# A change to a kernel

A Trainium2 kernel in raw Bass. Each change is traced through the code before it is run; then its result is given, and at the end why.

## The inputs

From the reference program:

~~~python
kernel_name = 'mk_early_fusion_d1_tok_img768_r4_c4f79b'
~~~

The reference program's inputs, by name, type and shape:

~~~text
x: float32 [4, 3, 96, 96]
txt: float32 [4, 512, 192]
L0_tok_curve: int32 [256, 2]
L0_tok_proj_w: float32 [192, 3]
L0_tok_proj_b: float32 [192]
L0_attn_Wq: float32 [192, 768]
L0_attn_Wk: float32 [192, 768]
L0_attn_Wv: float32 [192, 384]
L0_attn_Wg: float32 [192, 384]
L0_attn_Wo: float32 [384, 192]
L0_attn_gn_weight: float32 [384]
L0_attn_gn_bias: float32 [384]
L0_ffn_P: float32 [8, 192, 16]
L0_ffn_C: float32 [8, 64, 16]
L0_ffn_W1: float32 [8, 64, 16, 32]
L0_ffn_b1: float32 [8, 64, 32]
L0_ffn_W2: float32 [8, 64, 32, 16]
L0_ffn_b2: float32 [8, 64, 16]
L0_ffn_G1: float32 [128, 64]
L0_ffn_g1b: float32 [64]
L0_ffn_G2: float32 [64, 192]
L0_ffn_g2b: float32 [192]
~~~

## The kernel

This version passes the check below. Parts that the changes do not touch are left out, as marked.

~~~python
from contextlib import ExitStack
import concourse.bass as bass
from concourse import mybir
F32 = mybir.dt.float32
BF16 = mybir.dt.bfloat16
I32 = mybir.dt.int32
ALU = mybir.AluOpType
ACT = mybir.ActivationFunctionType
AXX = mybir.AxisListType.X
P = 128
B, CIN, IMG = 4, 3, 96
NPATCH, TXT, D = 256, 512, 192
D2 = D - P
T = NPATCH + TXT
CH = T // P
TILES = B * CH
PAIRS = TILES // 2
H, DQK, DV = 6, 128, 64
QK = H * DQK
HV = H * DV
VP = HV // P
S, R, M, TOPK, HID, GH = 8, 16, 64, 4, 32, 64
BLK = 512
NBLK = B * T // BLK
# ... lines 25 to 34 stand in the diff
def ds(start, size):
    return bass.ds(start, size)
def fused_layer(nc, t):
    out = t["out"]
# ... lines 39 to 45 stand in the diff
        def sb(name, shape, dt=F32):
            return alloc(ctx, name, shape, dt)
# ... lines 48 to 50 left out
        ident = sb("ident", [P, P])
        act_carrier = sb("act_carrier", [P, 1])
# ... lines 53 to 57 left out
        lns = sb("lns", [P, 4, TILES + 2])
        with ExitStack() as region:
# ... lines 60 to 68 stand in the diff
            taken = alloc(region, "taken", [P, S, M])
            wn = alloc(region, "wn", [P, S, M])
        gap = ctx.enter_context(nc.sbuf_tensor("region_one", [P, 2 * TILES * VP * P], F32))
        with ExitStack() as region:
# ... lines 73 to 99 left out
            pixT = alloc(region, "pixT", [B * CIN + 1, 2, P])
            wblk = alloc(region, "wblk", [B * CIN + 1, B * D])
# ... lines 102 to 108 stand in the diff
        g1 = sb("g1", [P, 2, GH])
        g1b = sb("g1b", [GH, 1])
        g2 = sb("g2", [GH + 1, D])
        uT = sb("uT", [GH + 1, BLK])
        wo = sb("wo", [P, VP, D])
        gnw = sb("gnw", [P, VP])
        gnb = sb("gnb", [P, VP])
        gmv = sb("gmv", [P, B, VP, 2])
# ... lines 117 to 136 stand in the diff
        def bank(n, a=0, b=512, p0=0, p1=P):
            return ps[p0:p1, n * 512 + a:n * 512 + b]
        block = ctx.enter_context(nc.Block())
        names = ("ld_img ld_text ld_attn ld_late ld_w1 ld_scr st_w1 st_z hot seen picked_s pix_t pixt_s img image "
                 "st1 ln_var ln_std xn_d xn_t xn_e "
                 "q0 q1 k0 k1 v0 v1 g0 g1s rq0 rq1 rk0 rk1 ve0 ve1 ge0 ge1 aq0 aq1 ak0 ak1 tq0 tq1 tk0 tk1 "
# ... lines 143 to 159 stand in the diff
            sp.dma_start(curve_n[:, :, :], t["curve"].rearrange("(n p) c -> p n c", p=P)).then_inc(s["ld_img"], 16)
            sp.dma_start(iota_p[:, :], t["iota_p"]).then_inc(s["ld_img"], 16)
# ... lines 162 to 165 left out
            sp.dma_start(ident[:, :], t["ident"]).then_inc(s["ld_img"], 16)
            for b in range(B):
                first = 12 * (b // 2) + 4 + b % 2
# ... lines 169 to 184 left out
            for dst, src in ((gnw[:, :], t["gnw"]), (gnb[:, :], t["gnb"]),
# ... lines 186 to 189 left out
                sp.dma_start(dst, src).then_inc(s["ld_late"], 16)
            sp.wait_ge(s["st_w1"], 96)
            for n, k in enumerate((0, 1, 0, 2, 0, 1)):
                sp.dma_start(w1st[R * n:R * n + R, :, :],
                             w1_parts[k].rearrange("(s r) n -> r s n", r=R)).then_inc(s["ld_scr"], 16)
            for k in range(3):
                sp.dma_start(w1st[96 + k:97 + k, :, :],
# ... lines 197 to 256 stand in the diff
            pe.wait_ge(s["ld_img"], 16 * 7)
            pe.wait_ge(s["hot"], 1)
            for n in range(2):
                for k in range(3):
                    mm = pe.matmul(bank(3 * n + k, 0, 384), row_hot[:, n * P:n * P + P],
# ... lines 262 to 264 left out
            for n in range(2):
                mm = pe.transpose(bank(6, n * P, n * P + P, 0, B * CIN + 1), pix[:, n, :], ident[:, :])
# ... lines 267 to 373 left out
            with pe.Fori(0, NBLK) as k:
                for x in range(4):
                    pe.wait_ge(s["yg_d"], k * 4 + x + 1)
                    pe.wait_ge(s["res"], LENT + k * 4)
                    for g in range(VP):
                        mm = pe.matmul(bank(2 + x, 0, D), yg[:, x, g, :], wo[:, g, :], start=(g == 0), stop=(g == VP - 1))
                    mm.then_inc(s["wo_s"], 1)
            def turn_x2(i):
                pe.wait_ge(s["x2_d"], i + 1)
                pe.wait_ge(s["x2_e"], LENT + i)
                for n in range(4):
                    pe.transpose(bank(4, n * P, n * P + P), x2[:, n, 0:P], ident[:, :])
                    mm = pe.transpose(bank(5, n * P, n * P + P, 0, D2), x2[:, n, P:D], ident[:, :])
                mm.then_inc(s["x2_t"], 1)
            def project_z(i):
                pe.wait_ge(s["x2_e"], LENT + i + 1)
# ... lines 390 to 492 stand in the diff
            act.copy(w1p[:, 0, :], w1f)
            act.copy(b1p[:, 0, :], b1f).then_inc(s["b_hi"], 1)
            act.wait_ge(s["pix_t"], 1)
            act.copy(pixT[:, :, :], bank(6, 0, 2 * P, 0, B * CIN + 1).rearrange("p (n t) -> p n t", n=2)).then_inc(s["pixt_s"], 1)
            act.wait_ge(s["img"], 1)
            for n in range(2):
                for k in range(2):
                    mm = act.copy(h[:, 12 * k + 2 * n:12 * k + 2 * n + 2, :],
# ... lines 501 to 551 left out
            def x2_out(i):
# ... lines 553 to 555 left out
                act.copy(x2T[0:D2, 1, :], bank(5, 0, 512, 0, D2)).then_inc(s["x2_e"], 1)
            def z_out(i):
                act.wait_ge(s["z_s"], LENT + i + 1)
                act.wait_ge(s["st_z"], LENT + 16 * i)
                act.copy(zT[:, ds(i * BLK, BLK)], bank(6))
                act.copy(zp[:, 0, :], bank(6)).then_inc(s["z_hi"], 1)
# ... lines 562 to 616 stand in the diff
            def link(ins):
                links[0] += 1
# ... lines 619 to 657 left out
            dve.tensor_tensor(b1p[:, 2, :], b1f, b1p[:, 1, :], ALU.subtract).then_inc(s["w1_lo"], 1)
# ... lines 659 to 754 left out
            with dve.Fori(0, NBLK) as k:
# ... lines 756 to 763 left out
                    dve.tensor_tensor(hx, bank(2 + x, 0, D), hx, ALU.add).then_inc(s["res"], 1)
                dve.wait_ge(s["res"], LENT + k * 4 + 4)
# ... lines 766 to 768 left out
                ins.then_inc(s["st1"], 1)
            dve.wait_ge(s["st1"], TILES + PAIRS + NBLK)
# ... lines 771 to 778 stand in the diff
                dve.wait_ge(s["x2_t"], LENT + i)
                for n in range(4):
# ... lines 781 to 784 left out
            def z_rest(i):
                dve.wait_ge(s["z_hi"], i + 1)
                dve.wait_ge(s["z_lo"], LENT + i)
                dve.tensor_tensor(zr[:, :], bank(6), zp[:, 0, :], ALU.subtract).then_inc(s["z_r"], 1)
            def z_low(i):
# ... lines 790 to 802 stand in the diff
                if g0 == 0:
                    dve.wait_ge(s["s_copied"], tile + 1)
                    dve.wait_ge(s["p_dist"], LENT + tile)
                    dve.wait_ge(s["p_taken"], LENT + tile)
                    carry_waits()
                for g in range(g0, g1):
                    ins = dve.max(top8[:, g, :], sc[:, g, 0:M])
                if g1 < S:
                    return
                ins.then_inc(s["t_top"], 1)
                dve.wait_ge(s["t_top"], tile * 3 + 1)
                dve.tensor_copy(top4[:, :, :], top8[:, :, 0:TOPK]).then_inc(s["t_top"], 1)
                dve.wait_ge(s["t_top"], tile * 3 + 2)
                dve.memset(top8[:, :, TOPK:8], FILLER).then_inc(s["t_top"], 1)
            def mark(tile, g0, g1):
                if g0 == 0:
                    dve.wait_ge(s["t_top"], tile * 3 + 3)
                    carry_waits()
                for g in range(g0, g1):
                    ins = dve.match_replace(mr[:, g, :], top8[:, g, :], sc[:, g, :], TAKEN)
                if g1 == S:
                    ins.then_inc(s["t_mr"], 1)
            def normaliser(tile):
                dve.wait_ge(s["e_done"], tile + 1)
                dve.wait_ge(s["p_w"], LENT + tile)
                dve.tensor_reduce(norm[:, 0, :], dist[:, S * M:].rearrange("p (s k) -> p s k", k=TOPK), AXX,
                                  ALU.add).then_inc(s["n_done"], 1)
                dve.wait_ge(s["n_done"], LENT + tile * 3 + 1)
                dve.tensor_scalar(norm[:, 0, :], norm[:, 0, :], -TAKEN, None, ALU.mult).then_inc(s["n_done"], 1)
                dve.wait_ge(s["n_done"], LENT + tile * 3 + 2)
                dve.reciprocal(norm[:, 1, :], norm[:, 0, :]).then_inc(s["n_done"], 1)
            x2_make(0)
            dve.memset(zst[96:99, :, :, :], 1.0).then_inc(s["ready"], 1)
# ... lines 836 to 891 stand in the diff
                pool.nop().then_inc(s[n], LENT)
            with pool.Fori(0, PAIRS) as k:
                for x in range(2):
                    for kind, what in enumerate("qk"):
                        n = 2 * x + kind
                        pool.wait_ge(s[f"r{what}{x}"], k + 1)
                        pool.tensor_tensor(t1[:, n, :, :].rearrange("p h d -> p (h d)"),
# ... lines 899 to 905 stand in the diff
                pool.wait_ge(s["s_copied"], tile + 1)
                pool.tensor_tensor(dist[:, 0:S * M].rearrange("p (s m) -> p s m", m=M), sc[:, :, 0:M],
# ... lines 908 to 933 stand in the diff
    return v.rearrange("p (o q d) -> p o q d", o=1, q=1).to_broadcast([v.shape[0], n, m, v.shape[1]])
def _last(v, n):
# ... lines 936 to 944 stand in the diff
    half = DQK // 2
    inv = 1.0 / 10000.0 ** (np.arange(half) / half)
# ... lines 947 to 955 left out
    row = (1 - gamma[:, None] ** (pos[None, :] + 1)) / (1 - gamma[:, None])
# ... lines 957 to 959 left out
    sel = np.zeros((3, 32, 8, 4, HID))
# ... lines 961 to 964 left out
    return {"rope": rope.astype(f), "oscale": osc.astype(f), "vscale": vsc.astype(f),
            "causal": np.triu(np.ones((P, P))).astype(f), "ident": np.eye(P, dtype=f),
            "sel": sel.reshape(96, 2, BLK).astype(f), "halves": halves.astype(f),
            "iota_p": np.arange(P, dtype=f)[:, None], "iota_x": np.tile(np.arange(IMG, dtype=f), (P, 1))}
def layouts(i):
# ... lines 970 to 973 left out
    for b in range(B):
        wblk[CIN * b:CIN * b + CIN, D * b:D * b + D] = g["L0_tok_proj_w"].T
        wblk[B * CIN, D * b:D * b + D] = g["L0_tok_proj_b"]
# ... lines 977 to 987 stand in the diff
        "x": g["x"], "txt": g["txt"], "curve": g["L0_tok_curve"], "wblk": wblk,
        "wcat": np.concatenate([g["L0_attn_Wq"], g["L0_attn_Wk"], g["L0_attn_Wv"], g["L0_attn_Wg"]], 1),
# ... lines 990 to 997 stand in the diff
    import concourse.bacc as bacc
# ... lines 999 to 1010 left out
~~~

## The check

Each version is built for the chip and then run in the instruction-level simulator with its race detector on. The run must end, and the outputs must be finite and agree with the reference within bounds. A version can fail by a data race, a semaphore race, a deadlock, NaN or inf, wrong values, a read of memory that it has not written, or a refusal by the build. The simulator fills memory that was never written with NaN and refuses most reads of bytes that still belong to an earlier tile.

## Change 1, to the kernel above

~~~diff
--- before.py
+++ after.py
@@ -25,10 +25,9 @@
 NIT = NBLK * 4
 LEAD = 5
 LENT = 1
-UNITS = 32
 RING = 16
-AHEAD = 6
-ABANK, WBANK, TURNS = 0, 3, 3
+GROUPS = NIT * 8
+JBANK, TBANK, WBANK, YBANK = 2, 4, 5, 7
 TAKEN = -2.0 ** 100
 FILLER = -2.0 ** 101
 EPS = 1e-5
@@ -39,7 +38,8 @@
     w1_parts = nc.dram_tensor("w1_parts", (3, P, M * HID), BF16, kind="Internal").ap()
     b1_parts = nc.dram_tensor("b1_parts", (3, P, P), BF16, kind="Internal").ap()
     z_parts = nc.dram_tensor("z_parts", (3, P, B * T), BF16, kind="Internal").ap()
-    w_parts = nc.dram_tensor("w_parts", (3, S * M, B * T), BF16, kind="Internal").ap()
+    w_parts = nc.dram_tensor("w_parts", (3, S * M // 2, B * T), BF16, kind="Internal").ap()
+    w_rows = nc.dram_tensor("w_rows", (2, M, NBLK, 2, BLK), F32, kind="Internal").ap()
     with ExitStack() as ctx:
         def alloc(stack, name, shape, dt=F32):
             return stack.enter_context(nc.sbuf_tensor(name, shape, dt))
@@ -60,9 +60,11 @@
             oT = alloc(region, "oT", [P, TILES, VP, P])
             gate = alloc(region, "gate", [P, TILES, VP, P])
         with ExitStack() as region:
-            ysum = alloc(region, "ysum", [P, 13, BLK])
+            ysum = alloc(region, "ysum", [P, 2 * NBLK, BLK])
             zst = alloc(region, "zst", [P, 2, 4, BLK], BF16)
-            wst = alloc(region, "wst", [P, 2, 4, BLK], BF16)
+            wst = alloc(region, "wst", [P, 2, 2, BLK], BF16)
+            wbc = alloc(region, "wbc", [P, 4, 2, BLK])
+            wT_odd = alloc(region, "wT_odd", [P, 4, BLK])
             sc = alloc(region, "sc", [P, S, M + 4])
             mr = alloc(region, "mr", [P, S, M + 4])
             dist = alloc(region, "dist", [P, S * M + S * TOPK])
@@ -102,7 +104,7 @@
         w1st = sb("w1st", [P, S, M * HID], BF16)
         zT = sb("zT", [P, B * T])
         w2cur = sb("w2cur", [P, 8, 4, 32])
-        b2w = sb("b2w", [P, 4, P])
+        b2w = sb("b2w", [P, S, 32])
         sel = sb("sel", [96, 8, P], BF16)
         cblk = sb("cblk", [P, S * M])
         pw = sb("pw", [P, 2, P])
@@ -117,20 +119,19 @@
         gtmp = sb("gtmp", [P, 6, B, VP])
         gscale = sb("gscale", [P, B, VP])
         gbias = sb("gbias", [P, B, VP])
-        yg = sb("yg", [P, 4, VP, P])
-        zcur = sb("zcur", [P, P])
         carrier = sb("carrier", [P, 1])
         top8 = sb("top8", [P, S, 8])
         top4 = sb("top4", [P, S, TOPK])
         norm = sb("norm", [P, 2, S])
-        wp = sb("wp", [P, 3, 4, P], BF16)
-        wr = sb("wr", [P, 4, P])
-        wT = sb("wT", [P, 4, P])
+        wp = sb("wp", [P, 3, 2, P], BF16)
+        wr = sb("wr", [P, 2, P])
+        wT_even = sb("wT_even", [P, 4, BLK])
         with ExitStack() as region:
             zp = alloc(region, "zp", [P, 3, BLK], BF16)
             zr = alloc(region, "zr", [P, BLK])
             x2 = alloc(region, "x2", [P, 4, D])
             x2T = alloc(region, "x2T", [P, 2, BLK])
+            yg = alloc(region, "yg", [P, 4, VP, P])
         ring = sb("ring", [P, RING, BLK])
         del gap
         ps = ctx.enter_context(nc.psum_tensor("ps", [P, 8 * 512], F32))
@@ -143,17 +144,25 @@
                  "eq0 eq1 ek0 ek1 sc0 sc1 m0 m1 st0s st1s o0 o1 oe0 oe1 se0 se1 reset dchain "
                  "gn_in gn_m gn_dev gn_v gn_std gn_done yn yg_d wo_s res "
                  "x2_d x2_t x2_e z_s z_hi z_r z_mid z_lo b_hi b_r b_mid "
-                 "a_full a_free w_full w_free w2_done y_kept zc s_full s_copied t_top t_mr p_dist p_taken e_done "
-                 "n_done p_em p_w t_full hi_done r_done mid_done lo_done w_stored stack w2_lo w2_hi wT_done b2_full y_begun sel_cast "
-                 "ready cleared w1_lo fin_y fin_u fin_g fin_o fin_h stored").split()
+                 "w_stored r_stored zst_ld wst_ld spread w2_lo w2_hi s_full s_copied t_full wT_done "
+                 "t_top t_mr p_dist p_taken e_done n_done p_em p_w hi_done r_done mid_done lo_done sel_cast "
+                 "duo_full duo_gelu duo_w duo_done two_full two_gelu two_done tri_full tri_gelu tri_done "
+                 "second_done y_kept u_full u_done o_full "
+                 "ready w1_lo fin_h stored").split()
         s = {n: sem(n) for n in names}
-        lent = ("oe0 se0 oe1 se1 m0 m1 o0 o1 aq0 aq1 ak0 ak1 x2_e x2_t z_s res wo_s y_begun "
-                "t_mr p_dist p_taken b2_full w_stored st_z fin_o fin_h s_full p_w lo_done t_full p_em n_done w2_done y_kept w_full xn_t z_r z_lo").split()
+        lent = ("oe0 se0 oe1 se1 m0 m1 o0 o1 aq0 aq1 ak0 ak1 x2_e x2_t z_s res wo_s "
+                "t_mr p_dist p_taken st_z p_w lo_done p_em n_done xn_t z_r z_lo").split()
         def attention_over(eng):
             for n in ("oe0", "oe1", "se0", "se1", "ge0", "ge1", "xn_e"):
                 eng.wait_ge(s[n], PAIRS + (n == "xn_e") + LENT * (n in lent))
         def settle(eng):
             eng.wait_ge(s["ready"], 1)
+        def gates_of(tile):
+            blk, col = divmod(tile, 4)
+            return (wT_odd if blk % 2 else wT_even)[:, :, col * P:col * P + P]
+        def place(g):
+            i, n = divmod(g, 8)
+            return i, n, i // 4, (i // 2) % 2, i % 2
         @block.sync
         def _(sp):
             sp.dma_start(curve_bc[:, :, :], _bcast(t["curve"], IMG)).then_inc(s["ld_img"], 16)
@@ -197,60 +206,88 @@
                              b1_parts[k].rearrange("(o s a) n -> o s (a n)", o=1, s=S)).then_inc(s["ld_scr"], 16)
             def store_z(i):
                 sp.wait_ge(s["z_lo"], LENT + i + 1)
-                sp.dma_start(z_parts[:, :, ds(i * BLK, BLK)].rearrange("k p n -> p k n"),
+                sp.dma_start(z_parts[:, :, i * BLK:i * BLK + BLK].rearrange("k p n -> p k n"),
                              zp[:, :, :]).then_inc(s["st_z"], 16)
+            def store_rows(tile):
+                sp.wait_ge(s["wT_done"], tile + 1)
+                blk, col = divmod(tile, 4)
+                for jj in range(2):
+                    sp.dma_start(w_rows[:, :, blk, jj, col * P:col * P + P].rearrange("a m n -> m a n"),
+                                 gates_of(tile)[M * jj:M * jj + M, 1:4:2, :]).then_inc(s["r_stored"], 16)
             def store_gates(tile):
                 sp.wait_ge(s["lo_done"], LENT + tile + 1)
                 for k in range(3):
-                    sp.dma_start(w_parts[k, :, ds(tile * P, P)].rearrange("(g p) n -> p g n", p=P),
+                    sp.dma_start(w_parts[k, :, tile * P:tile * P + P].rearrange("(g p) n -> p g n", p=P),
                                  wp[:, k, :, :]).then_inc(s["w_stored"], 16)
-            def load_stack(i, par, blk, a, kt):
+            def load_z(m):
+                blk, a = divmod(m, 2)
+                if m >= 2:
+                    sp.wait_ge(s["tri_full"], 16 * (m - 1))
                 for n, k in enumerate((0, 0, 1, 0, 2, 1)):
-                    sp.dma_start(zst[R * n:R * n + R, ds(par, 1), :, :].rearrange("p o j n -> p (o j) n"),
-                                 z_parts[k, ds(a * (4 * R), 4 * R), ds(blk * BLK, BLK)]
-                                 .rearrange("(j r) n -> r j n", r=R)).then_inc(s["stack"], 16)
+                    sp.dma_start(zst[R * n:R * n + R, m % 2, :, :],
+                                 z_parts[k, a * (4 * R):a * (4 * R) + 4 * R, blk * BLK:blk * BLK + BLK]
+                                 .rearrange("(j r) n -> r j n", r=R)).then_inc(s["zst_ld"], 16)
+            def load_gates(i):
+                _, _, blk, a, kt = place(8 * i)
+                sp.wait_ge(s["w_stored"], 48 * min(TILES, 4 * blk + 4))
+                if i >= 2:
+                    sp.wait_ge(s["duo_w"], 8 * (i - 1))
                 for k in range(3):
-                    sp.dma_start(wst[32 * k:32 * k + 32, ds(par, 1), :, :].rearrange("p o j n -> p (o j) n"),
-                                 _gate_rows(w_parts, k, a, kt, blk)).then_inc(s["stack"], 16)
-            def load_w2(i, combo, half):
+                    row = w_parts[k, a * P:a * P + P, blk * BLK:blk * BLK + BLK]
+                    sp.dma_start(wst[32 * k:32 * k + 32, i % 2, :, :],
+                                 row.rearrange("(j e m) n -> e m j n", j=2, e=2)[kt]).then_inc(s["wst_ld"], 16)
+            def load_w2(i, half):
+                if i > 0:
+                    sp.wait_ge(s["second_done"], 8 * (i - 1) + 4 * half + 4)
                 sp.dma_start(w2cur[:, 4 * half:4 * half + 4, :, :].rearrange("p q j r -> p (q j r)"),
-                             t["w2"][ds(combo, 1), :, 512 * half:512 * half + 512]
-                             .rearrange("o p n -> (o p) n")).then_inc(s["w2_hi" if half else "w2_lo"], 16)
+                             t["w2"][i % 4, :, 512 * half:512 * half + 512]).then_inc(s["w2_hi" if half else "w2_lo"], 16)
+            def spread(g):
+                i, n, blk, a, kt = place(g)
+                sp.wait_ge(s["r_stored"], 32 * (4 * blk + 4))
+                if g >= 4:
+                    sp.wait_ge(s["two_done"], g - 3)
+                    sp.wait_ge(s["tri_done"], g - 3)
+                m = 32 * kt + 4 * n
+                sp.dma_start(wbc[:, g % 4, :, :].rearrange("p j n -> p (j n)"),
+                             w_rows[a, m:m + 4, blk, :, :].rearrange("m j n -> m (j n)")
+                             .rearrange("(o m) n -> o m n", o=1).to_broadcast([HID, 4, 2 * BLK])).then_inc(s["spread"], 16)
+            def store_out(blk):
+                sp.wait_ge(s["fin_h"], blk + 1)
+                for x in range(2):
+                    sp.dma_start(out[2 * (blk // 3) + x, (blk % 3) * 2 * P:(blk % 3) * 2 * P + 2 * P, :]
+                                 .rearrange("(k p) e -> p k e", p=P),
+                                 h[:, blk * 4 + x:blk * 4 + 4:2, :]).then_inc(s["stored"], 16)
             store_z(0)
-            with sp.Fori(0, LEAD) as i:
+            for i in range(LEAD):
                 store_z(i + 1)
+                store_rows(i)
                 store_gates(i)
             sp.wait_ge(s["st_z"], LENT + 16 * NBLK)
-            sp.wait_ge(s["w_stored"], LENT + 48 * LEAD)
-            sp.wait_ge(s["cleared"], 1)
-            load_stack(0, 0, 0, 0, 0)
-            load_w2(0, 0, 0)
-            def step(i, gates, last=False):
-                sp.wait_ge(s["w2_done"], LENT + 8 * i + 1)
-                load_w2(i, i % 4, 1)
-                if last:
-                    return
-                sp.wait_ge(s["w_full"], LENT + UNITS * i)
-                sp.wait_ge(s["stack"], 144 * (i + 1))
-                sp.wait_ge(s["w_stored"], LENT + gates)
-                n = i + 1
-                load_stack(n, n % 2, n // 4, (n // 2) % 2, n % 2)
-                sp.wait_ge(s["w2_done"], LENT + 8 * i + 5)
-                load_w2(n, n % 4, 0)
-            with sp.Fori(0, NIT - LEAD) as i:
-                step(i, 48 * (i + LEAD))
-                store_gates(i + LEAD)
-            with sp.Fori(NIT - LEAD, NIT - 1) as i:
-                step(i, 48 * TILES)
-            step(NIT - 1, 48 * TILES, last=True)
-            with sp.Fori(0, 2) as bb:
-                with sp.Fori(0, 3) as cb:
-                    blk = bb * 3 + cb
-                    sp.wait_ge(s["fin_h"], LENT + blk + 1)
-                    for x in range(2):
-                        sp.dma_start(out[ds(bb * 2 + x, 1), ds(cb * 2 * P, 2 * P), :]
-                                     .rearrange("o (k p) e -> p (o k) e", p=P),
-                                     h[:, ds(blk * 4 + x, 3), :][:, 0:3:2, :]).then_inc(s["stored"], 16)
+            load_z(0)
+            load_gates(0)
+            load_w2(0, 0)
+            load_w2(0, 1)
+            for g in range(3):
+                spread(g)
+            for g in range(GROUPS):
+                i, n = divmod(g, 8)
+                tile = i - 1 + LEAD
+                if g + 3 < GROUPS:
+                    spread(g + 3)
+                if n == 1 and i > 0:
+                    load_w2(i, 1)
+                if n == 2 and LEAD <= tile < TILES:
+                    store_rows(tile)
+                if n == 4 and LEAD <= tile < TILES:
+                    store_gates(tile)
+                if n == 5 and i % 2 == 0 and i + 2 < NIT:
+                    load_z(i // 2 + 1)
+                if n == 6 and i + 1 < NIT:
+                    load_w2(i + 1, 0)
+                    load_gates(i + 1)
+                if n == 7 and i % 4 == 0 and i > 0:
+                    store_out(i // 4 - 1)
+            store_out(NBLK - 1)
             sp.wait_ge(s["stored"], 16 * 2 * NBLK)
         @block.tensor
         def _(pe):
@@ -390,103 +427,127 @@
                 pe.wait_ge(s["z_r"], LENT + i)
                 pe.matmul(bank(6), pw[:, 0, :], x2T[:, 0, :], start=True, stop=False)
                 pe.matmul(bank(6), pw[0:D2, 1, :], x2T[0:D2, 1, :], start=False, stop=True).then_inc(s["z_s"], 1)
-            def scores(tile):
-                pe.wait_ge(s["y_begun"], LENT + tile)
-                pe.wait_ge(s["zc"], tile + 1)
-                pe.matmul(bank(7), zcur[:, :], cblk[:, :], start=True, stop=True).then_inc(s["s_full"], 1)
-            def turn_gates(tile):
+            def scores(tile, to):
+                mm = pe.matmul(bank(to), zT[:, tile * P:tile * P + P], cblk[:, :], start=True, stop=True)
+                mm.then_inc(s["s_full"], 1)
+            def turn_gates(tile, to):
                 pe.wait_ge(s["p_w"], LENT + tile + 1)
                 for g in range(4):
-                    mm = pe.transpose(bank(7, g * P, g * P + P),
+                    mm = pe.transpose(bank(to, g * P, g * P + P),
                                       wn[:, 2 * g:2 * g + 2, :].rearrange("p s m -> p (s m)"), ident[:, :])
                 mm.then_inc(s["t_full"], 1)
-            def gated_b2(tile):
-                pe.wait_ge(s["wT_done"], tile + 1)
-                for a in range(2):
-                    for g in range(2):
-                        mm = pe.matmul(bank(7, a * P, a * P + P), b2w[:, 2 * a + g, :], wT[:, 2 * a + g, :],
-                                       start=(g == 0), stop=(g == 1))
-                mm.then_inc(s["b2_full"], 1)
             turn_x2(0)
             project_z(0)
-            with pe.Fori(0, LEAD) as i:
-                scores(i)
+            for i in range(LEAD):
+                pe.wait_ge(s["z_hi"], i // 4 + 1)
+                pe.wait_ge(s["wT_done"], i)
+                scores(i, 7)
                 turn_x2(i + 1)
                 project_z(i + 1)
-                turn_gates(i)
-                gated_b2(i)
-            pe.wait_ge(s["cleared"], 1)
+                pe.wait_ge(s["s_copied"], i + 1)
+                turn_gates(i, 7)
+            pe.wait_ge(s["wT_done"], LEAD)
             pe.wait_ge(s["z_r"], LENT + NBLK)
+            pe.wait_ge(s["z_hi"], NBLK)
             pe.wait_ge(s["sel_cast"], 1)
-            pe.matmul(bank(6), ring[:, RING - 1, 0:P], ring[:, RING - 1, :], start=True, stop=True)
             pe.wait_ge(s["ld_scr"], 16 * 9)
-            w1flat = w1st[:, :, :].rearrange("p s n -> p (s n)")
-            zflat = zst[:, :, :, :].rearrange("p a j n -> p (a j n)")
-            wflat = wst[:, :, :, :].rearrange("p a j n -> p (a j n)")
-            def turn_short(v):
-                return 1 if v < UNITS % TURNS else 0
-            def first(i, u):
-                m = i + 1 if u >= UNITS else i
-                v = u % UNITS
-                n, j = v // 4, v % 4
-                if v == 0:
-                    pe.wait_ge(s["stack"], 144 * (m + 1))
-                pe.wait_ge(s["a_free"], UNITS * i + u + 1 + turn_short(v))
-                base = ((m // 2) % 2) * (4 * M * HID) + (m % 2) * (32 * HID)
-                pe.matmul(bank(ABANK + v % TURNS), w1flat[0:99, ds(base + (j * (M * HID) + n * P), P)],
-                          zflat[0:99, ds((m % 2) * (4 * BLK) + j * BLK, BLK)],
-                          start=True, stop=True).then_inc(s["a_full"], 1)
-            def second(n, wait):
-                pe.wait_ge(s["w_free"], wait + TURNS)
+            def first(g, j):
+                i, n, blk, a, kt = place(g)
+                to = (0, 1, JBANK + g % 2, TBANK)[j]
+                col = kt * (32 * HID) + n * P
+                return pe.matmul(bank(to), w1st[0:99, 4 * a + j, col:col + P], zst[0:99, (i // 2) % 2, j, :],
+                                 start=True, stop=True)
+            def duo_firsts(g):
+                if g % 16 == 0:
+                    pe.wait_ge(s["zst_ld"], 96 * (g // 16 + 1))
+                if g > 0:
+                    pe.wait_ge(s["duo_gelu"], g)
+                first(g, 0)
+                first(g, 1).then_inc(s["duo_full"], 1)
+            def two_first(g):
+                if g >= 2:
+                    pe.wait_ge(s["two_done"], g - 1)
+                first(g, 2).then_inc(s["two_full"], 1)
+            def tri_first(g):
+                i, n, blk, a, kt = place(g)
+                if g > 0:
+                    pe.wait_ge(s["tri_gelu"], g)
+                if n == 0 and i + LEAD < TILES:
+                    scores(i + LEAD, TBANK)
+                    pe.wait_ge(s["s_copied"], i + LEAD + 1)
+                if n == 1 and i > 0 and i - 1 + LEAD < TILES:
+                    turn_gates(i - 1 + LEAD, TBANK)
+                    pe.wait_ge(s["wT_done"], i + LEAD)
+                if n == 5 and i % 4 == 0 and i > 0:
+                    first_final(i // 4 - 1, TBANK)
+                    pe.wait_ge(s["u_done"], i // 4)
+                first(g, 3).then_inc(s["tri_full"], 1)
+            def duo_gates(g):
+                i, n, blk, a, kt = place(g)
+                if n == 0:
+                    pe.wait_ge(s["wst_ld"], 48 * (i + 1))
+                if g > 0:
+                    pe.wait_ge(s["duo_done"], g)
+                for j in range(2):
+                    mm = pe.matmul(bank(WBANK + j), sel[:, n, :], wst[0:96, i % 2, j, :], start=True, stop=True)
+                mm.then_inc(s["duo_w"], 1)
+            def second(g):
+                i, n, blk, a, kt = place(g)
+                if n == 0:
+                    pe.wait_ge(s["w2_lo"], 16 * (i + 1))
+                if n == 4:
+                    pe.wait_ge(s["w2_hi"], 16 * (i + 1))
+                if n == 0 and kt == 0:
+                    pe.wait_ge(s["wT_done"], 4 * blk + 4)
+                    if g > 0:
+                        pe.wait_ge(s["y_kept"], g // 16)
+                    rows = wT_odd if blk % 2 else wT_even
+                    for j in range(4):
+                        pe.matmul(bank(YBANK, 0, 512, 32 * j, 32 * j + 32), b2w[:, 4 * a + j, :],
+                                  rows[:, 2 * a + j // 2, :], start=True, stop=False, skip_group_check=True)
+                pe.wait_ge(s["duo_done"], g + 1)
+                pe.wait_ge(s["two_done"], g + 1)
+                pe.wait_ge(s["tri_done"], g + 1)
                 for j in range(4):
-                    mm = pe.matmul(bank(6, 0, 512, 32 * j, 32 * j + 32), w2cur[:, n, j, :], ring[:, (4 * n + j) % RING, :],
-                                   start=(n == 0), stop=(n == 7), skip_group_check=True)
-                mm.then_inc(s["w2_done"], 1)
-                return mm
-            def iteration(i, prep, last=False):
-                for n in range(8):
-                    for j in range(4):
-                        u = 4 * n + j
-                        pe.wait_ge(s["w_free"], UNITS * i + u + 1 + turn_short(u))
-                        pe.matmul(bank(WBANK + u % TURNS), sel[:, n, :],
-                                  wflat[0:96, ds((i % 2) * (4 * BLK) + j * BLK, BLK)],
-                                  start=True, stop=True).then_inc(s["w_full"], 1)
-                        if not last or u + AHEAD < UNITS:
-                            first(i, u + AHEAD)
-                    if n == 0:
-                        second(7, UNITS * i)
-                    else:
-                        if n == 1:
-                            pe.wait_ge(s["y_kept"], LENT + i + 1)
-                            pe.wait_ge(s["w2_lo"], 16 * (i + 1))
-                        if n == 5:
-                            pe.wait_ge(s["w2_hi"], 16 * (i + 1))
-                        second(n - 1, UNITS * i + 4 * n)
-                    if prep and n == 0:
-                        scores(i + LEAD)
-                    if prep and n == 5:
-                        turn_gates(i + LEAD)
-                    if prep and n == 6:
-                        gated_b2(i + LEAD)
-            for u in range(AHEAD):
-                first(0, u)
-            with pe.Fori(0, NIT - LEAD) as i:
-                iteration(i, True)
-            with pe.Fori(NIT - LEAD, NIT - 1) as i:
-                iteration(i, False)
-            iteration(NIT - 1, False, last=True)
-            second(7, UNITS * NIT)
-            with pe.Fori(0, NBLK) as i:
-                pe.wait_ge(s["fin_y"], i + 1)
+                    mm = pe.matmul(bank(YBANK, 0, 512, 32 * j, 32 * j + 32), w2cur[:, n, j, :],
+                                   ring[:, (4 * g + j) % RING, :],
+                                   start=False, stop=(n == 7 and kt == 1), skip_group_check=True)
+                mm.then_inc(s["second_done"], 1)
+            def first_final(blk, to):
+                pe.wait_ge(s["y_kept"], 2 * blk + 2)
                 for a in range(2):
-                    mm = pe.matmul(bank(0, 0, 512, 0, GH), g1[:, a, :], ysum[:, ds(i * 2 + a + 1, 1), :]
-                                   .rearrange("p o n -> p (o n)"), start=(a == 0), stop=(a == 1))
-                mm.then_inc(s["fin_u"], 1)
-                pe.wait_ge(s["fin_g"], i + 1)
-                pe.wait_ge(s["fin_h"], LENT + i)
+                    mm = pe.matmul(bank(to, 0, 512, 0, GH), g1[:, a, :], ysum[:, 2 * blk + a, :],
+                                   start=(a == 0), stop=(a == 1))
+                mm.then_inc(s["u_full"], 1)
+            def second_final(blk):
+                pe.wait_ge(s["u_done"], blk + 1)
                 for n in range(4):
-                    mm = pe.matmul(bank(1 + n, 0, D), uT[:, n * P:n * P + P], g2[:, :], start=True, stop=True)
-                mm.then_inc(s["fin_o"], 1)
+                    mm = pe.matmul(bank(WBANK + n // 2, (n % 2) * D, (n % 2) * D + D), uT[:, n * P:n * P + P], g2[:, :],
+                                   start=True, stop=True)
+                mm.then_inc(s["o_full"], 1)
+            duo_firsts(0)
+            duo_gates(0)
+            two_first(0)
+            tri_first(0)
+            for g in range(GROUPS):
+                i, n = divmod(g, 8)
+                if g + 1 < GROUPS:
+                    duo_firsts(g + 1)
+                if g >= 2:
+                    second(g - 2)
+                if n == 7 and i % 4 == 0 and i > 0:
+                    pe.wait_ge(s["duo_done"], g + 1)
+                    second_final(i // 4 - 1)
+                    pe.wait_ge(s["fin_h"], i // 4)
+                if g + 1 < GROUPS:
+                    duo_gates(g + 1)
+                    two_first(g + 1)
+                    tri_first(g + 1)
+            second(GROUPS - 2)
+            second(GROUPS - 1)
+            pe.wait_ge(s["tri_gelu"], GROUPS)
+            first_final(NBLK - 1, TBANK)
+            second_final(NBLK - 1)
         @block.scalar
         def _(act):
             act.wait_ge(s["ld_w1"], 32)
@@ -562,55 +623,65 @@
             def z_mid(i):
                 act.wait_ge(s["z_r"], LENT + i + 1)
                 act.copy(zp[:, 1, :], zr[:, :]).then_inc(s["z_mid"], 1)
-            def copy_scores(tile):
-                act.wait_ge(s["s_full"], LENT + tile + 1)
+            def copy_scores(tile, at):
+                act.wait_ge(s["s_full"], tile + 1)
                 act.wait_ge(s["p_taken"], LENT + tile)
                 act.wait_ge(s["p_dist"], LENT + tile)
-                act.copy(sc[:, :, 0:M], bank(7).rearrange("p (s m) -> p s m", m=M)).then_inc(s["s_copied"], 1)
+                act.copy(sc[:, :, 0:M], bank(at).rearrange("p (s m) -> p s m", m=M)).then_inc(s["s_copied"], 1)
             def exps(tile):
                 act.wait_ge(s["p_dist"], LENT + tile + 1)
                 act.activation(dist[:, :], dist[:, :], ACT.Exp).then_inc(s["e_done"], 1)
-            def high_part(tile):
-                act.wait_ge(s["t_full"], LENT + tile + 1)
-                act.wait_ge(s["w_stored"], LENT + 48 * tile)
-                act.copy(wp[:, 0, :, :].rearrange("p g n -> p (g n)"), bank(7)).then_inc(s["hi_done"], 1)
-                act.wait_ge(s["b2_full"], LENT + tile)
-                act.copy(wT[:, :, :].rearrange("p g n -> p (g n)"), bank(7)).then_inc(s["wT_done"], 1)
+            def keep_gates(tile, at):
+                act.wait_ge(s["t_full"], tile + 1)
+                if tile >= 8:
+                    act.wait_ge(s["r_stored"], 32 * (tile - 7))
+                    act.wait_ge(s["lo_done"], LENT + tile - 7)
+                act.copy(gates_of(tile), bank(at).rearrange("p (g n) -> p g n", g=4)).then_inc(s["wT_done"], 1)
             x2_out(0)
             z_out(0)
             z_mid(0)
             act.wait_ge(s["ready"], 1)
             act.activation(act_carrier[:, :], ident[:, 0:1], ACT.Exp)
-            with act.Fori(0, LEAD) as i:
-                copy_scores(i)
+            for i in range(LEAD):
+                copy_scores(i, 7)
                 x2_out(i + 1)
                 z_out(i + 1)
                 exps(i)
                 z_mid(i + 1)
-                high_part(i)
-            def iteration(i, prep):
-                for n in range(8):
-                    for j in range(4):
-                        u = 4 * n + j
-                        act.wait_ge(s["a_full"], UNITS * i + u + 1)
-                        act.activation(ring[:, u % RING, :], bank(ABANK + u % TURNS), ACT.Gelu_apprx_tanh).then_inc(s["a_free"], 1)
-                        if prep and u == 9:
-                            copy_scores(i + LEAD)
-                        if prep and u == 19:
-                            exps(i + LEAD)
-                        if prep and u == 29:
-                            high_part(i + LEAD)
-            act.wait_ge(s["cleared"], 1)
-            act.activation(act_carrier[:, :], ident[:, 0:1], ACT.Gelu_apprx_tanh).then_inc(s["a_free"], TURNS)
-            with act.Fori(0, NIT - LEAD) as i:
-                iteration(i, True)
-            with act.Fori(NIT - LEAD, NIT) as i:
-                iteration(i, False)
-            with act.Fori(0, NBLK) as i:
-                act.wait_ge(s["fin_u"], i + 1)
-                act.wait_ge(s["fin_o"], LENT + i)
-                act.activation(uT[0:GH, :], bank(0, 0, 512, 0, GH), ACT.Gelu_apprx_tanh,
-                               bias=g1b[:, :]).then_inc(s["fin_g"], 1)
+                keep_gates(i, 7)
+            def keep_y(m):
+                act.wait_ge(s["second_done"], 16 * m + 16)
+                act.copy(ysum[:, m, :], bank(YBANK)).then_inc(s["y_kept"], 1)
+            def final_gelu(blk, at):
+                act.wait_ge(s["u_full"], blk + 1)
+                if blk > 0:
+                    act.wait_ge(s["o_full"], blk)
+                act.activation(uT[0:GH, :], bank(at, 0, 512, 0, GH), ACT.Gelu_apprx_tanh,
+                               bias=g1b[:, :]).then_inc(s["u_done"], 1)
+            act.wait_ge(s["st_z"], LENT + 16 * NBLK)
+            act.wait_ge(s["sel_cast"], 1)
+            for g in range(GROUPS):
+                i, n = divmod(g, 8)
+                slot = (4 * g) % RING
+                act.wait_ge(s["duo_full"], g + 1)
+                act.activation(ring[:, slot:slot + 2, :].rearrange("p a n -> p (a n)"), ps[:, 0:2 * BLK],
+                               ACT.Gelu_apprx_tanh).then_inc(s["duo_gelu"], 1)
+                if g >= 18 and g % 16 == 2:
+                    keep_y(g // 16 - 1)
+                act.wait_ge(s["two_full"], g + 1)
+                act.activation(bank(JBANK + g % 2), bank(JBANK + g % 2), ACT.Gelu_apprx_tanh).then_inc(s["two_gelu"], 1)
+                if n == 0 and i + LEAD < TILES:
+                    copy_scores(i + LEAD, TBANK)
+                if n == 1 and i > 0 and i - 1 + LEAD < TILES:
+                    keep_gates(i - 1 + LEAD, TBANK)
+                if n == 5 and i % 4 == 0 and i > 0:
+                    final_gelu(i // 4 - 1, TBANK)
+                act.wait_ge(s["tri_full"], g + 1)
+                act.activation(ring[:, slot + 3, :], bank(TBANK), ACT.Gelu_apprx_tanh).then_inc(s["tri_gelu"], 1)
+                if n == 3 and i + LEAD < TILES:
+                    exps(i + LEAD)
+            keep_y(2 * NBLK - 1)
+            final_gelu(NBLK - 1, TBANK)
         @block.vector
         def _(dve):
             links = [0]
@@ -771,8 +842,6 @@
             dve.wait_ge(s["dchain"], links[0])
             moments(2, 0)
             dve.wait_ge(s["yg_d"], TILES)
-            dve.memset(ysum[:, 0, :], 0.0)
-            dve.memset(w2cur[:, 7, :, :], 0.0)
             dve.memset(uT[:, :], 1.0)
             dve.memset(sc[:, :, M:M + 4], FILLER)
             def x2_make(i):
@@ -790,13 +859,6 @@
                 dve.wait_ge(s["z_mid"], i + 1)
                 dve.wait_ge(s["z_r"], LENT + i + 1)
                 dve.tensor_tensor(zp[:, 2, :], zr[:, :], zp[:, 1, :], ALU.subtract).then_inc(s["z_lo"], 1)
-            def begin_sums(tile, blk, col):
-                dve.wait_ge(s["b2_full"], LENT + tile + 1)
-                dve.tensor_copy(ysum[:, ds(blk * 2 + 1, 2), ds(col, P)],
-                         bank(7, 0, 2 * P).rearrange("p (a n) -> p a n", a=2)).then_inc(s["y_begun"], 1)
-            def place_z(tile):
-                dve.wait_ge(s["s_full"], LENT + tile)
-                dve.tensor_copy(zcur[:, :], zT[:, ds(tile * P, P)]).then_inc(s["zc"], 1)
             def carry_waits():
                 dve.memset(carrier[:, :], 0.0)
             def largest(tile, g0, g1):
@@ -836,56 +898,40 @@
             z_rest(0)
             z_low(0)
             dve.wait_ge(s["ready"], 1)
-            with dve.Fori(0, LEAD) as i:
-                place_z(i)
+            for i in range(LEAD):
                 x2_make(i + 1)
                 largest(i, 0, S)
                 mark(i, 0, S)
                 z_rest(i + 1)
                 normaliser(i)
                 z_low(i + 1)
-                begin_sums(i, i // 4, (i % 4) * P)
-            dve.wait_ge(s["st_z"], LENT + 16 * NBLK)
-            dve.memset(ring[:, RING - 4:RING, :], 0.0).then_inc(s["cleared"], 1)
-            def keep_sums(i, slot, begun):
-                dve.wait_ge(s["w2_done"], LENT + 8 * i + 1)
-                dve.wait_ge(s["y_kept"], LENT + i)
-                dve.wait_ge(s["y_begun"], LENT + begun)
-                v = ysum[:, slot, :].rearrange("p o n -> p (o n)")
-                dve.tensor_tensor(v, bank(6), v, ALU.add).then_inc(s["y_kept"], 1)
-            def iteration(i, prep):
-                for n in range(8):
-                    for j in range(4):
-                        u = 4 * n + j
-                        dve.wait_ge(s["a_free"], UNITS * i + u + 1 + TURNS)
-                        dve.wait_ge(s["w_full"], LENT + UNITS * i + u + 1)
-                        dve.tensor_tensor(ring[:, u % RING, :], bank(WBANK + u % TURNS), ring[:, u % RING, :],
-                                          ALU.mult).then_inc(s["w_free"], 1)
-                        if prep and u == 0:
-                            place_z(i + LEAD)
-                        if prep and u in (9, 10):
-                            largest(i + LEAD, 4 * (u - 9), 4 * (u - 8))
-                        if prep and u in (12, 13):
-                            mark(i + LEAD, 4 * (u - 12), 4 * (u - 11))
-                        if prep and u == 17:
-                            normaliser(i + LEAD)
-                        if prep and u == 29:
-                            begin_sums(i + LEAD, (i + LEAD) // 4, ((i + LEAD) % 4) * P)
-                    if n == 0:
-                        keep_sums(i, ds((i + 1) // 2, 1), i + LEAD - 1 if prep else TILES)
-            dve.memset(carrier[:, :], 0.0).then_inc(s["w_free"], TURNS)
-            with dve.Fori(0, NIT - LEAD) as i:
-                iteration(i, True)
-            with dve.Fori(NIT - LEAD, NIT) as i:
-                iteration(i, False)
-            keep_sums(NIT, slice(12, 13), TILES)
-            dve.wait_ge(s["y_kept"], LENT + NIT + 1)
-            dve.memset(carrier[:, :], 0.0).then_inc(s["fin_y"], NBLK)
-            with dve.Fori(0, NBLK) as i:
-                dve.wait_ge(s["fin_o"], LENT + i + 1)
-                v = h[:, ds(i * 4, 4), :]
-                src = ps[:, 512:5 * 512].rearrange("p (n f) -> p n f", n=4)[:, :, 0:D]
-                dve.tensor_tensor(v, src, v, ALU.add).then_inc(s["fin_h"], 1)
+            def finish(blk):
+                dve.wait_ge(s["o_full"], blk + 1)
+                v = h[:, 4 * blk:4 * blk + 4, :].rearrange("p (k q) e -> p k (q e)", k=2)
+                o = ps[:, WBANK * 512:WBANK * 512 + 1024].rearrange("p (k f) -> p k f", k=2)[:, :, 0:2 * D]
+                dve.tensor_tensor(v, o, v, ALU.add).then_inc(s["fin_h"], 1)
+            for g in range(GROUPS):
+                i, n = divmod(g, 8)
+                slot = (4 * g) % RING
+                tile = i + LEAD
+                dve.wait_ge(s["duo_gelu"], g + 1)
+                dve.wait_ge(s["duo_w"], g + 1)
+                v = ring[:, slot:slot + 2, :].rearrange("p a n -> p (a n)")
+                dve.tensor_tensor(v, ps[:, WBANK * 512:WBANK * 512 + 1024], v, ALU.mult).then_inc(s["duo_done"], 1)
+                if n == 7 and i % 4 == 0 and i > 0:
+                    finish(i // 4 - 1)
+                dve.wait_ge(s["two_gelu"], g + 1)
+                dve.wait_ge(s["spread"], 16 * (g + 1))
+                dve.tensor_tensor(ring[:, slot + 2, :], bank(JBANK + g % 2), wbc[:, g % 4, 0, :],
+                                  ALU.mult).then_inc(s["two_done"], 1)
+                if tile < TILES:
+                    if n < 2:
+                        largest(tile, 4 * n, 4 * n + 4)
+                    if n in (2, 3, 4):
+                        mark(tile, 3 * (n - 2), min(S, 3 * (n - 1)))
+                    if n == 5:
+                        normaliser(tile)
+            finish(NBLK - 1)
         @block.gpsimd
         def _(pool):
             for n in lent:
@@ -899,7 +945,7 @@
                                            t1[:, n, :, :].rearrange("p h d -> p (h d)"),
                                            t2[:, n, :, :].rearrange("p h d -> p (h d)"),
                                            ALU.add).then_inc(s[f"a{what}{x}"], 1)
-            def gates(tile):
+            def distances(tile):
                 pool.wait_ge(s["p_em"], LENT + tile)
                 pool.wait_ge(s["n_done"], LENT + tile * 3)
                 pool.wait_ge(s["t_top"], tile * 3 + 3)
@@ -908,26 +954,61 @@
                                    _last(top4[:, :, 0], M), ALU.subtract)
                 pool.tensor_tensor(dist[:, S * M:].rearrange("p (s k) -> p s k", k=TOPK), top4[:, :, :],
                                    _last(top4[:, :, 0], TOPK), ALU.subtract).then_inc(s["p_dist"], 1)
+            def chosen(tile):
                 pool.wait_ge(s["t_mr"], LENT + tile + 1)
+                pool.wait_ge(s["p_w"], LENT + tile)
                 pool.tensor_tensor(taken[:, :, :], sc[:, :, 0:M], mr[:, :, 0:M], ALU.subtract).then_inc(s["p_taken"], 1)
+            def chosen_exps(tile):
                 pool.wait_ge(s["p_taken"], LENT + tile + 1)
                 pool.wait_ge(s["e_done"], tile + 1)
-                pool.wait_ge(s["t_full"], LENT + tile)
                 pool.tensor_tensor(taken[:, :, :], dist[:, 0:S * M].rearrange("p (s m) -> p s m", m=M),
                                    taken[:, :, :], ALU.mult).then_inc(s["p_em"], 1)
+            def weights(tile):
                 pool.wait_ge(s["p_em"], LENT + tile + 1)
                 pool.wait_ge(s["n_done"], LENT + tile * 3 + 3)
+                if tile > 0:
+                    pool.wait_ge(s["t_full"], tile)
                 pool.tensor_tensor(wn[:, :, :], taken[:, :, :], _last(norm[:, 1, :], M), ALU.mult).then_inc(s["p_w"], 1)
+            def high_part(tile):
                 pool.wait_ge(s["wT_done"], tile + 1)
-                pool.tensor_tensor(wr[:, :, :], wT[:, :, :], wp[:, 0, :, :], ALU.subtract).then_inc(s["r_done"], 1)
-                settle(pool)
+                if tile > 0:
+                    pool.wait_ge(s["w_stored"], 48 * tile)
+                pool.tensor_copy(wp[:, 0, :, :], gates_of(tile)[:, 0:4:2, :]).then_inc(s["hi_done"], 1)
+                pool.wait_ge(s["hi_done"], tile + 1)
+                pool.tensor_tensor(wr[:, :, :], gates_of(tile)[:, 0:4:2, :], wp[:, 0, :, :], ALU.subtract).then_inc(s["r_done"], 1)
+            def low_parts(tile):
                 pool.wait_ge(s["r_done"], tile + 1)
                 pool.tensor_copy(wp[:, 1, :, :], wr[:, :, :]).then_inc(s["mid_done"], 1)
                 pool.wait_ge(s["mid_done"], tile + 1)
                 pool.tensor_tensor(wp[:, 2, :, :], wr[:, :, :], wp[:, 1, :, :], ALU.subtract).then_inc(s["lo_done"], 1)
             pool.wait_ge(s["ready"], 1)
-            with pool.Fori(0, TILES) as i:
-                gates(i)
+            for tile in range(LEAD):
+                distances(tile)
+                chosen(tile)
+                chosen_exps(tile)
+                weights(tile)
+                high_part(tile)
+                low_parts(tile)
+            for g in range(GROUPS):
+                i, n = divmod(g, 8)
+                tile = i + LEAD
+                slot = (4 * g + 3) % RING
+                pool.wait_ge(s["tri_gelu"], g + 1)
+                pool.wait_ge(s["spread"], 16 * (g + 1))
+                pool.tensor_tensor(ring[:, slot, :], ring[:, slot, :], wbc[:, g % 4, 1, :], ALU.mult).then_inc(s["tri_done"], 1)
+                if LEAD < tile <= TILES and n == 1:
+                    high_part(tile - 1)
+                if LEAD < tile <= TILES and n == 2:
+                    low_parts(tile - 1)
+                if tile < TILES:
+                    if n == 1:
+                        distances(tile)
+                    if n == 4:
+                        chosen(tile)
+                    if n == 5:
+                        chosen_exps(tile)
+                    if n == 6:
+                        weights(tile)
 def _mid(v, n):
     return v.rearrange("p (o d) -> p o d", o=1).to_broadcast([v.shape[0], n, v.shape[1]])
 def _mid2(v, n, m):
@@ -936,9 +1017,6 @@
     return v.rearrange("p (d o) -> p d o", o=1).to_broadcast([v.shape[0], v.shape[1], n])
 def _bcast(v, n):
     return v.rearrange("(o n) c -> o n c", o=1).to_broadcast([n, v.shape[0], v.shape[1]])
-def _gate_rows(w_parts, k, a, kt, blk):
-    v = w_parts[k, :, ds(blk * BLK, BLK)].rearrange("(a j e m) n -> a e m j n", a=2, j=4, e=2)
-    return v[ds(a, 1), ds(kt, 1)].rearrange("a e m j n -> (a e m) j n")
 def constants():
     import numpy as np
     pos = np.arange(T, dtype=np.float64)
@@ -977,11 +1055,21 @@
     cblk = np.zeros((S, R, S, M), f)
     for k in range(S):
         cblk[k, :, k, :] = g["L0_ffn_C"][k].T
-    w2 = np.zeros((2, 2, 4, HID, 8, 4, 32), f)
-    w2[..., 0:R] = g["L0_ffn_W2"].reshape(2, 4, 2, 8, 4, HID, R).transpose(0, 2, 4, 5, 3, 1, 6)
-    b2 = np.zeros((2, M, 4, 4, 32), f)
+    w2 = np.zeros((2, 2, 8, 4, P, 32), f)
     for k in range(S):
-        b2[k % 2, :, k // 2, k % 4, 0:R] = g["L0_ffn_b2"][k]
+        v = g["L0_ffn_W2"][k].reshape(2, 8, 4, HID, R)
+        if k % 4 >= 2:
+            v = v.transpose(0, 1, 3, 2, 4)
+        w2[k // 4, :, :, k % 4, :, 0:R] = v.reshape(2, 8, P, R)
+    w2 = w2.transpose(0, 1, 4, 2, 3, 5)
+    w1 = g["L0_ffn_W1"].transpose(0, 2, 1, 3).copy()
+    b1 = g["L0_ffn_b1"].copy()
+    for k in (2, 3, 6, 7):
+        w1[k] = w1[k].reshape(R, M // 4, 4, HID).transpose(0, 1, 3, 2).reshape(R, M, HID)
+        b1[k] = b1[k].reshape(M // 4, 4, HID).transpose(0, 2, 1).reshape(M, HID)
+    b2 = np.zeros((2, M, S, 32), f)
+    for k in range(S):
+        b2[k % 2, :, k, 0:R] = g["L0_ffn_b2"][k]
     g1 = np.zeros((4, 32, 2, GH), f)
     g1[:, 0:R] = g["L0_ffn_G1"].reshape(2, 4, R, GH).transpose(1, 2, 0, 3)
     return {
@@ -990,8 +1078,8 @@
         "wo": g["L0_attn_Wo"], "gnw": g["L0_attn_gn_weight"].reshape(VP, P).T,
         "gnb": g["L0_attn_gn_bias"].reshape(VP, P).T,
         "pw": g["L0_ffn_P"].transpose(1, 0, 2).reshape(D, S * R), "cblk": cblk.reshape(P, S * M),
-        "w1": g["L0_ffn_W1"].transpose(0, 2, 1, 3).reshape(P, M * HID), "b1": g["L0_ffn_b1"].reshape(P, P),
-        "w2": w2.reshape(4, P, 1024), "b2": b2.reshape(P, 4, P), "g1": g1.reshape(P, 2, GH),
+        "w1": w1.reshape(P, M * HID), "b1": b1.reshape(P, P),
+        "w2": w2.reshape(4, P, 1024), "b2": b2.reshape(P, S, 32), "g1": g1.reshape(P, 2, GH),
         "g1b": g["L0_ffn_g1b"].reshape(GH, 1), "g2": np.concatenate([g["L0_ffn_G2"], g["L0_ffn_g2b"][None]], 0),
     }
 def kernel(**inputs):
~~~

### Trace

1. Inventory, in diff order.
- Constants: UNITS, AHEAD and TURNS go; GROUPS = 24*8 = 192; banks 0-1 duo firsts, 2-3 JBANK, 4 TBANK, 5-6 WBANK, 7 YBANK.
- DRAM: w_parts halves to 256 rows; w_rows (2,64,6,2,512) F32 is new.
- SBUF: ysum is 12 slots, wst is halved, wbc and wT_odd join the first region, wT_even is new, yg moves under `ring`, b2w is [P,8,32].
- Semaphores: new names including `r_stored`, `zst_ld`, `wst_ld`, `spread`, duo/two/tri counters; `lent` shrinks.
- SP: unrolled; store_rows, load_z, load_gates, spread and store_out.
- PE, ACT, DVE, Pool: unrolled by group; Pool multiplies ring slot 3.
- Host: w1, b1, w2 and b2 are relaid.

2. Does the first region still fit under `region_one`, which is 2*24*3*128*4 = 73728 bytes? ysum 24576 + zst 8192 + wst 4096 + wbc 16384 + wT_odd 8192 + sc, mr, dist 6528 + taken, wn 4096 = 72064. It fits by 1664 bytes.

3. Is yg under ring safe? zp 3072 + zr 2048 + x2 3072 + x2T 4096 + yg 6144 = 18432, against ring's 32768. ACT, the first ring writer, waits `s["st_z"], LENT + 16 * NBLK`, which follows z_lo, z_s and PE's earlier yg matmuls. DVE and Pool write ring only after two_gelu or tri_gelu. This is ordered. Tensors placed after b2w shift down; the attention region's extent is in left-out lines, so no claim is made about that shift.

4. Layouts. w_parts row a*128 + j*64 + e*32 + m comes from `gates_of(tile)[:, 0:4:2, :]`, which holds heads 4a and 4a+1. w_rows takes groups 1 and 3, heads 4a+2+jj. spread fills partition p = hid*4 + m, and w1, b1 and w2 for k%4 >= 2 are transposed to HID-major. w2 index i%4 equals 2a+kt. b2w[:,4a+j] meets rows 2a+j//2. The values agree.

5. Ring reuse: group g uses slots 4g%16, so g overwrites g-4. second(g-4) is issued in PE iteration g-2, before duo_firsts(g) in iteration g-1. Matmuls complete in program order, so duo_full = g+1 covers it.

6. PSUM. JBANK g%2 is rewritten after `two_done` >= g-1, which is group g-2. TBANK is shared by scores, turn_gates and first_final, each followed by s_copied, wT_done or u_done. WBANK is rewritten after duo_done or fin_h. YBANK's first b2 matmul per quadrant has start=True, and the later ones add. y_kept >= g//16 guards the overwrite. No bank conflict appears.

7. Is there a cycle? ACT's keep_y(0) at g=18 waits second_done 16, and second(15) is issued in PE iteration 17. That iteration starts with duo_firsts(18), needing duo_gelu 18, which is already given. second(16) in iteration 18 waits y_kept 1; that iteration's duo_gelu 19 comes before keep_y in ACT's order. SP's load_w2(i,1) waits second_done 8i, from PE iteration 8i+1, needing only spreads already issued. No cycle is found.

8. DMA counters shared by several transfers: do waits identify a transfer? `w_stored`: Pool's high_part(tile) waits 48*tile before rewriting wp, so tile 4's stores follow completion of tiles 0-3. A wait for 192 is therefore unambiguous. `zst_ld`: load_z(1) is issued at SP g=5 after spread(8) waited two_done 5, which follows PE's zst_ld 96. It is serialised. `wst_ld` for i+1 is issued at n=6, after two_done values that lie behind PE's wait for i. That is also serialised.

9. `r_stored`: store_rows waits only `s["wT_done"], tile + 1` and issues two DMAs. In the lead loop five tiles give 10 DMAs, 160 increments. wT_done 5 comes from t_full and p_w. Pool's part of that chain waits for w_stored, never r_stored, and keep_gates waits for r_stored only from tile 8. So tile 4's row stores can be issued while tile 3's are unfinished.

10. spread(0) then waits `32 * (4 * blk + 4)` = 128 of a possible 160. Does sharing SP's queue close this? The Trainium skill's DMA page says completion is not FIFO per issuing engine, and warns that two in-flight DMAs sharing a semaphore can satisfy a wait early. Sharing the queue alone does not close it.

11. `spread` itself: `for g in range(3): spread(g)` issues three DMAs on one semaphore, with no completion wait between them; only g >= 4 waits for anything on wbc. DVE's first wait is `s["spread"], 16 * (g + 1)` = 16. Increments from spread(1) or spread(2) can meet it before spread(0) is complete. Pool has the same wait on `wbc[:, g % 4, 1, :]`. In the middle, at g=40, SP may have issued spreads to 43 while the consumer waits for 656; the same ambiguity holds. At g=191 the wait is the total, 3072, and is sound. The earlier code avoided this with `sp.wait_ge(s["stack"], 144 * (i + 1))` before the next load; that wait is removed, and `spread` has no counterpart.

12. Operand legality. The in-place gelu on PSUM is fp32. Pool touches only SBUF. DVE's multiply has one PSUM input. spread's destination is [128,1024] while its source is [32,4,1024], with equal element count; the Trainium skill does not say whether a builder accepts that, so no refusal rests on it.

13. Weighing: sizes, layouts, banks and progress hold on the printed lines. The certain flaw is counter ambiguity, perhaps first at spread(0)'s wait for r_stored 128 and then at DVE's and Pool's waits on `spread`. It exists on every schedule as an unordered increment against a wait, while the stale reads behind it depend on timing. A semaphore race is forecast; a build refusal over the spread shapes is the lesser risk.

Verdict before the run: it fails with a semaphore race (chance of passing: 14 in 100).

### Result

The version failed with a semaphore race.

~~~text
SemaphoreRace: DVE (I-7801) waits for semaphore $188 spread >= 16, which can be met by SP (I-168) (incremented it to 16) and also by SP (I-174) (incremented it to 64): on hardware the wait may pass after either.
~~~

## Trying a fix

Steps 11 and 10 found it. DVE's `spread` wait for 16 counts `spread(0)` (I-168); `spread(3)` (I-174, to 64) is ordered after neither. One semaphore per `wbc` slot keeps the prefetch: reuse follows both consumers. Against step 10's `r_stored` doubt, each tile's stores are held behind earlier completions.

~~~diff
--- before.py
+++ after.py
@@ -145,5 +145,5 @@
                  "gn_in gn_m gn_dev gn_v gn_std gn_done yn yg_d wo_s res "
                  "x2_d x2_t x2_e z_s z_hi z_r z_mid z_lo b_hi b_r b_mid "
-                 "w_stored r_stored zst_ld wst_ld spread w2_lo w2_hi s_full s_copied t_full wT_done "
+                 "w_stored r_stored zst_ld wst_ld spread0 spread1 spread2 spread3 w2_lo w2_hi s_full s_copied t_full wT_done "
                  "t_top t_mr p_dist p_taken e_done n_done p_em p_w hi_done r_done mid_done lo_done sel_cast "
                  "duo_full duo_gelu duo_w duo_done two_full two_gelu two_done tri_full tri_gelu tri_done "
@@ -210,4 +210,6 @@
                              zp[:, :, :]).then_inc(s["st_z"], 16)
             def store_rows(tile):
+                if tile > 0:
+                    sp.wait_ge(s["r_stored"], 32 * tile)
                 sp.wait_ge(s["wT_done"], tile + 1)
                 blk, col = divmod(tile, 4)
@@ -251,5 +253,5 @@
                 sp.dma_start(wbc[:, g % 4, :, :].rearrange("p j n -> p (j n)"),
                              w_rows[a, m:m + 4, blk, :, :].rearrange("m j n -> m (j n)")
-                             .rearrange("(o m) n -> o m n", o=1).to_broadcast([HID, 4, 2 * BLK])).then_inc(s["spread"], 16)
+                             .rearrange("(o m) n -> o m n", o=1).to_broadcast([HID, 4, 2 * BLK])).then_inc(s[f"spread{g % 4}"], 16)
             def store_out(blk):
                 sp.wait_ge(s["fin_h"], blk + 1)
@@ -922,5 +924,5 @@
                     finish(i // 4 - 1)
                 dve.wait_ge(s["two_gelu"], g + 1)
-                dve.wait_ge(s["spread"], 16 * (g + 1))
+                dve.wait_ge(s[f"spread{g % 4}"], 16 * (g // 4 + 1))
                 dve.tensor_tensor(ring[:, slot + 2, :], bank(JBANK + g % 2), wbc[:, g % 4, 0, :],
                                   ALU.mult).then_inc(s["two_done"], 1)
@@ -995,5 +997,5 @@
                 slot = (4 * g + 3) % RING
                 pool.wait_ge(s["tri_gelu"], g + 1)
-                pool.wait_ge(s["spread"], 16 * (g + 1))
+                pool.wait_ge(s[f"spread{g % 4}"], 16 * (g // 4 + 1))
                 pool.tensor_tensor(ring[:, slot, :], ring[:, slot, :], wbc[:, g % 4, 1, :], ALU.mult).then_inc(s["tri_done"], 1)
                 if LEAD < tile <= TILES and n == 1:
~~~

For each slot, `spread(g)` waits for `two_done` and `tri_done` of g - 3, so its increment follows both waits on group g - 4. The new `r_stored` wait counts only stores already issued, so it closes no cycle. Three more semaphores take the printed names from 127 to 130. The other shared DMA counters recount as ordered. The main remaining risk is a data race or wrong values that the first error hid. Chance of passing: 76 in 100.

The patched version passed the check.

The pass confirms that one semaphore per `wbc` slot cures the reported race, with four spreads still able to be in flight; the patched version was not run on a chip. The `r_stored` hunk was not tested alone, and the failing message did not name that counter, so step 10's slip is not proven by a run. Of the two steps that the try credits, only step 11 found the reported race; step 10 is about `r_stored`. That hunk gives up overlap between the row stores of successive tiles.

## Why change 1 failed

For a wait for at least a count, an increment that it did not count is safe when it is ordered after that wait or after the increments that it counted. The Trainium skill's DMA page gives the hardware ground: two DMAs in flight on one semaphore can fill a wait through the later one's early engine completions, seen on trn2 as stale data.

Before the change, SP's wait on `stack` separated one load from the next. On a chip, DVE or Pool could multiply by gates not yet landed; this was not run.

The trace in hindsight. Step 11 decided it: several `spread` DMAs in flight against a wait of 16. Its 656 at g = 40 and 3072 at g = 191 recount correctly. The message adds the fourth DMA, count 64, issued at SP's g = 0.

Step 13 expected the race "first at spread(0)'s wait for r_stored 128"; the reported wait is `spread >= 16` instead. The figures of steps 9 and 10, 160 possible against 128, recount correctly. The patched version orders these stores as well, so its pass does not show whether the checker refuses them unordered.

The pass settles step 12's doubt for the build: the `spread` shapes are accepted. Step 3 is false in "DVE and Pool write ring only after two_gelu or tri_gelu": DVE multiplies into `ring[:, slot:slot + 2, :]` after `duo_gelu` and `duo_w`. `duo_gelu` also comes after ACT's wait on `st_z`, so the step's conclusion stands. Step 3 left the shift of later tensors to left-out lines.

To carry over. When a change prefetches DMAs into a rotating buffer, check whether each later DMA on the same semaphore that a consumer's wait does not count is ordered after that wait, or after the completions that the wait counts. If it is ordered after neither, a running count does not identify the transfer. One semaphore per slot, with reuse gated on every consumer of that slot, is one cure; holding the later DMA until the earlier ones have completed is another.
